# Semaphore waits that guard buffer reuse in the fused slot-attention and MoE kernel, and the counting of output stores

A Trainium2 kernel in raw Bass, reviewed for correctness before it was run.

## The reference

~~~python
import numpy as np
import jax
import jax.numpy as jnp
def _softmax(x, axis=-1):
    return jax.nn.softmax(x, axis=axis)
def _gelu(x):
    return jax.nn.gelu(x, approximate=True)
def _silu(x):
    return jax.nn.silu(x)
def _sigmoid(x):
    return jax.nn.sigmoid(x)
def _layernorm(x, axis=-1, eps=1e-05):
    m = jnp.mean(x, axis=axis, keepdims=True)
    v = jnp.var(x, axis=axis, keepdims=True)
    return (x - m) / jnp.sqrt(v + eps)
def _scatter_add(tgt, idx, src, axis=0):
    return tgt.at[idx].add(src)
def _segment_sum(src, seg, n):
    return jax.ops.segment_sum(src, seg, n)
kernel_name = 'mk_xattn_ffn_d1_seqx_r8_e52e14'
def setup_inputs(seed: int=0):
    np.random.seed(seed)
    _w = jnp.asarray
    def _rec_inputs():
        import jax
        import jax.numpy as jnp
        _rk = jax.random.key(seed)
        x = -9.806e-05 + 1 * jax.random.normal(jax.random.fold_in(_rk, 1), (32, 56, 128), jnp.float32)
        _lenS = 56 - jax.random.randint(jax.random.fold_in(_rk, 7), (32,), 0, max(1, 56 // 4) + 1, jnp.int32)
        _lenS2 = 1500 - jax.random.randint(jax.random.fold_in(_rk, 8), (32,), 0, max(1, 1500 // 4) + 1, jnp.int32)
        _ctx_1024P = jax.random.normal(jax.random.fold_in(_rk, 11), (32, 16, 128), jnp.float32)
        _ctx_1024c = jax.random.dirichlet(jax.random.fold_in(_rk, 511), 0.3 * jnp.ones((16,), jnp.float32), (32, 1500))
        _ctx_1024t = jnp.einsum('bsk,bkd->bsd', _ctx_1024c, _ctx_1024P)
        _ctx_1024t = _ctx_1024t * jax.lax.rsqrt(jnp.mean(jnp.square(_ctx_1024t)) + 1e-12) * 0.953939
        ctx_1024 = -1.52775e-05 + 0.999936 * (_ctx_1024t + 0.3 * jax.random.normal(jax.random.fold_in(_rk, 611), (32, 1500, 128), jnp.float32))
        return (x, ctx_1024)
    x, ctx_1024 = _rec_inputs()
    def _L0_xattn_setup():
        import jax, jax.numpy as jnp
        import numpy as np
        D = 128
        NUM_ITERS = 3
        EPS = 1e-06
        SCALE = D ** (-0.5)
        def rmsnorm(x, w, eps=EPS):
            return x * jax.lax.rsqrt(jnp.mean(x * x, axis=-1, keepdims=True) + eps) * w
        def gru_cell(x, h, wih, whh, bih, bhh):
            gx = x @ wih.T + bih
            gh = h @ whh.T + bhh
            xr, xz, xn = jnp.split(gx, 3, axis=-1)
            hr, hz, hn = jnp.split(gh, 3, axis=-1)
            r = jax.nn.sigmoid(xr + hr)
            z = jax.nn.sigmoid(xz + hz)
            n = jnp.tanh(xn + r * hn)
            return (1.0 - z) * n + z * h
        key = jax.random.key(seed)
        ks = jax.random.split(key, 8)
        B, K, M, d = (8, 64, 512, D)
        w_std = d ** (-0.5)
        return {'slots': jax.random.normal(ks[0], (B, K, d), jnp.float32), 'P': jax.random.normal(ks[1], (B, M, d), jnp.float32), 'Wq': jax.random.normal(ks[2], (d, d), jnp.float32) * w_std, 'Wk': jax.random.normal(ks[3], (d, d), jnp.float32) * w_std, 'Wv': jax.random.normal(ks[4], (d, d), jnp.float32) * w_std, 'gru_wih': jax.random.normal(ks[5], (3 * d, d), jnp.float32) * w_std, 'gru_whh': jax.random.normal(ks[6], (3 * d, d), jnp.float32) * w_std, 'gru_bih': jnp.zeros((3 * d,), jnp.float32), 'gru_bhh': jnp.zeros((3 * d,), jnp.float32), 'slot_norm_w': jnp.ones((d,), jnp.float32), 'input_norm_w': jnp.ones((d,), jnp.float32)}
    _L0_xattn_all = _L0_xattn_setup()
    _L0_xattn_in = {k: v for k, v in _L0_xattn_all.items() if k in ('Wq', 'Wk', 'Wv', 'gru_wih', 'gru_whh', 'gru_bih', 'gru_bhh', 'slot_norm_w', 'input_norm_w')}
    del _L0_xattn_all
    def _L0_ffn_setup():
        import jax, jax.numpy as jnp
        import numpy as np
        B, S, D, E, K = (4, 256, 128, 8, 2)
        H = 4 * D
        key = jax.random.key(seed)
        k0, k1, k2, k3 = jax.random.split(key, 4)
        x = jax.random.normal(k0, (B, S, D), dtype=jnp.float32)
        router_w = jax.random.normal(k1, (E, D), dtype=jnp.float32) * 0.02
        w1 = jax.random.normal(k2, (E, H, D), dtype=jnp.float32) * 0.02
        w2 = jax.random.normal(k3, (E, D, H), dtype=jnp.float32) * 0.02
        return {'x': x, 'router_w': router_w, 'w1': w1, 'w2': w2}
    _L0_ffn_all = _L0_ffn_setup()
    _L0_ffn_in = {k: v for k, v in _L0_ffn_all.items() if k in ('router_w', 'w1', 'w2')}
    del _L0_ffn_all
    return {'x': x, 'ctx_1024': ctx_1024, 'L0_xattn_Wq': _L0_xattn_in['Wq'], 'L0_xattn_Wk': _L0_xattn_in['Wk'], 'L0_xattn_Wv': _L0_xattn_in['Wv'], 'L0_xattn_gru_wih': _L0_xattn_in['gru_wih'], 'L0_xattn_gru_whh': _L0_xattn_in['gru_whh'], 'L0_xattn_gru_bih': _L0_xattn_in['gru_bih'], 'L0_xattn_gru_bhh': _L0_xattn_in['gru_bhh'], 'L0_xattn_slot_norm_w': _L0_xattn_in['slot_norm_w'], 'L0_xattn_input_norm_w': _L0_xattn_in['input_norm_w'], 'L0_ffn_router_w': _L0_ffn_in['router_w'], 'L0_ffn_w1': _L0_ffn_in['w1'], 'L0_ffn_w2': _L0_ffn_in['w2']}
def reference(x, ctx_1024, L0_xattn_Wq, L0_xattn_Wk, L0_xattn_Wv, L0_xattn_gru_wih, L0_xattn_gru_whh, L0_xattn_gru_bih, L0_xattn_gru_bhh, L0_xattn_slot_norm_w, L0_xattn_input_norm_w, L0_ffn_router_w, L0_ffn_w1, L0_ffn_w2):
    import jax
    import jax.numpy as jnp
    def _L0_xattn_ref(slots, P, Wq, Wk, Wv, gru_wih, gru_whh, gru_bih, gru_bhh, slot_norm_w, input_norm_w):
        import jax, jax.numpy as jnp
        import numpy as np
        D = 128
        NUM_ITERS = 3
        EPS = 1e-06
        SCALE = D ** (-0.5)
        def rmsnorm(x, w, eps=EPS):
            return x * jax.lax.rsqrt(jnp.mean(x * x, axis=-1, keepdims=True) + eps) * w
        def gru_cell(x, h, wih, whh, bih, bhh):
            gx = x @ wih.T + bih
            gh = h @ whh.T + bhh
            xr, xz, xn = jnp.split(gx, 3, axis=-1)
            hr, hz, hn = jnp.split(gh, 3, axis=-1)
            r = jax.nn.sigmoid(xr + hr)
            z = jax.nn.sigmoid(xz + hz)
            n = jnp.tanh(xn + r * hn)
            return (1.0 - z) * n + z * h
        Pn = rmsnorm(P, input_norm_w)
        k_proj = Pn @ Wk.T
        v_proj = Pn @ Wv.T
        for _ in range(NUM_ITERS):
            sn = rmsnorm(slots, slot_norm_w)
            q_proj = sn @ Wq.T
            scores = jnp.einsum('bkd,bmd->bkm', q_proj, k_proj) * SCALE
            attn = jax.nn.softmax(scores, axis=-2)
            attn = attn / (jnp.sum(attn, axis=-1, keepdims=True) + EPS)
            updates = jnp.einsum('bkm,bmd->bkd', attn, v_proj)
            slots = gru_cell(updates, slots, gru_wih, gru_whh, gru_bih, gru_bhh)
        return slots
    def _L0_ffn_ref(x, router_w, w1, w2):
        import jax, jax.numpy as jnp
        import numpy as np
        B, S, D, E, K = (4, 256, 128, 8, 2)
        H = 4 * D
        b, s, d = x.shape
        e = router_w.shape[0]
        logits = jnp.einsum('bsd,ed->bse', x, router_w)
        probs = jax.nn.softmax(logits, axis=-1)
        topk_vals, topk_idx = jax.lax.top_k(probs, K)
        x_flat = x.reshape(b * s, d)
        vals = topk_vals.reshape(b * s, K)
        idx = topk_idx.reshape(b * s, K)
        out = jnp.zeros_like(x_flat)
        for eid in range(e):
            w = jnp.sum(jnp.where(idx == eid, vals, jnp.zeros((), x.dtype)), axis=-1)
            h = jax.nn.gelu(x_flat @ w1[eid].T, approximate=False)
            y = h @ w2[eid].T
            out = out + w[:, None] * y
        return out.reshape(b, s, d)
    x = x + _L0_xattn_ref(_layernorm(x, axis=-1), ctx_1024, L0_xattn_Wq, L0_xattn_Wk, L0_xattn_Wv, L0_xattn_gru_wih, L0_xattn_gru_whh, L0_xattn_gru_bih, L0_xattn_gru_bhh, L0_xattn_slot_norm_w, L0_xattn_input_norm_w)
    x = x + _L0_ffn_ref(_layernorm(x, axis=-1), L0_ffn_router_w, L0_ffn_w1, L0_ffn_w2)
    return x
_drawn_inputs = setup_inputs
def setup_inputs(seed=0):
    import zlib
    import numpy as np
    out = dict(_drawn_inputs(seed))
    spreads = {'L0_xattn_gru_bih': (0.0, 0.1),
     'L0_xattn_gru_bhh': (0.0, 0.1),
     'L0_xattn_slot_norm_w': (1.0, 0.6),
     'L0_xattn_input_norm_w': (1.0, 0.2)}
    factors = {'L0_ffn_router_w': 6.592, 'L0_ffn_w1': 5.789, 'L0_ffn_w2': 5.736}
    for name, (base, spread) in spreads.items():
        noise = np.random.default_rng([zlib.crc32(name.encode()), seed]).standard_normal(out[name].shape)
        drawn = base * np.exp(spread * noise) if base else spread * noise
        out[name] = jnp.asarray(drawn.astype(out[name].dtype))
    for name, factor in factors.items():
        out[name] = (out[name] * factor).astype(out[name].dtype)
    return out
~~~

## The kernel before

This version passed the check below.

~~~python
from contextlib import ExitStack
import concourse.bass as bass
from concourse import mybir
from concourse.alu_op_type import AluOpType as ALU
ACT = mybir.ActivationFunctionType
F32 = mybir.dt.float32
AX_X = mybir.AxisListType.X
BATCH, SLOTS, D = 32, 56, 128
TOKENS = 1500
TP = 125
CHUNKS = TOKENS // TP
HALF = CHUNKS // 2
ITERS = 3
PAIR = 8
NPAIR = BATCH // PAIR
GROUP = PAIR // 2
GW = GROUP * SLOTS
PW = PAIR * SLOTS
ROWS = 2 * SLOTS
RT = PW // ROWS
STEPS = ITERS * PAIR
GSTEPS = ITERS * 2
PTILES = 3
PTW = TOKENS // PTILES
CPT = CHUNKS // PTILES
EXPERTS, HIDDEN = 8, 512
HC = HIDDEN // D
WTILES = EXPERTS
SCALE = float(D) ** -0.5
EPS_RMS, EPS_ATTN, EPS_LN = 1e-6, 1e-6, 1e-5
DMA = 16
XDMA_ROWS = 112
def slot_attention_moe(nc, x, ctx, wq, wk, wv, wih, whh, bih, bhh, slot_w, input_w, router, w1, w2, out):
    with ExitStack() as stack:
        def sb(name, shape, dt=F32):
            return stack.enter_context(nc.sbuf_tensor(name, shape, dt))
        def psum(name, shape):
            return stack.enter_context(nc.psum_tensor(name, shape, F32))
        def sem(name):
            return stack.enter_context(nc.semaphore(name))
        ctx_rows = sb("ctx_rows", [128, PAIR, CHUNKS, D])
        ctx_cols = sb("ctx_cols", [128, PAIR, TOKENS])
        square = sb("square", [128, 2, CHUNKS, D])
        ssq = sb("ssq", [128, 2, CHUNKS])
        ctx_ms = sb("ctx_ms", [128, 2, CHUNKS])
        ctx_rstd = sb("ctx_rstd", [128, 2, CHUNKS])
        shifted = sb("shifted", [128, 2, CHUNKS, SLOTS])
        attn = sb("attn", [128, 4, CHUNKS, SLOTS])
        top = sb("top", [128, 2, CHUNKS])
        den = sb("den", [128, 2, CHUNKS])
        rden = sb("rden", [128, 2, CHUNKS])
        h = sb("h", [128, 2, GW])
        qk = sb("qk", [128, 2, GW])
        h_sq = sb("h_sq", [128, GW])
        ln_ms = sb("ln_ms", [128, GW])
        h_rstd = sb("h_rstd", [128, GW])
        inv_sum = sb("inv_sum", [128, GW])
        upd = sb("upd", [128, GW])
        gates = sb("gates", [128, 2 * GW])
        npre = sb("npre", [128, GW])
        nexp = sb("nexp", [128, GW])
        cand = sb("cand", [128, GW])
        diff = sb("diff", [128, GW])
        x_in = sb("x_in", [ROWS, RT, D])
        acc = sb("acc", [ROWS, RT, D])
        normed = sb("normed", [ROWS, RT, D])
        stats = sb("stats", [ROWS, RT, 6])
        mv = sb("mv", [ROWS, RT, 2])
        row_var = sb("row_var", [ROWS, RT])
        row_rstd = sb("row_rstd", [ROWS, RT])
        ycols = sb("ycols", [128, PW])
        hidden = sb("hidden", [128, 2, HC, PW])
        w1_t = sb("w1_t", [128, EXPERTS, HIDDEN])
        w2_t = sb("w2_t", [128, EXPERTS, HC, D])
        stage = sb("stage", [128, 2, HC, D])
        router_raw = sb("router_raw", [EXPERTS, D])
        router_t = sb("router_t", [128, EXPERTS])
        wq_sb = sb("wq_sb", [128, D])
        wk_sb = sb("wk_sb", [128, D])
        wv_sb = sb("wv_sb", [128, D])
        gru_raw = sb("gru_raw", [128, 6, D])
        wih_t = sb("wih_t", [128, 3 * D])
        wx_t = sb("wx_t", [128, 3 * D])
        wh_t = sb("wh_t", [128, 3 * D])
        wqk = sb("wqk", [128, D])
        vec_raw = sb("vec_raw", [8, D])
        vec = sb("vec", [128, 8])
        key_scale = sb("key_scale", [128, 1])
        value_scale = sb("value_scale", [128, 1])
        neg_rz = sb("neg_rz", [128, 2])
        neg_2bn = sb("neg_2bn", [128, 1])
        ident = sb("ident", [128, 128])
        ones = sb("ones", [128, 128])
        eps_col = sb("eps_col", [128, 1])
        ssq_eps = sb("ssq_eps", [128, CHUNKS])
        var_eps = sb("var_eps", [ROWS, RT])
        spare = sb("spare", [128, 1])
        mhalf = sb("mhalf", [128, CHUNKS])
        rank = sb("rank", [ROWS, RT, EXPERTS])
        rs_z = sb("rs_z", [ROWS, RT, EXPERTS])
        rs_e = sb("rs_e", [ROWS, RT, EXPERTS])
        rs_p = sb("rs_p", [ROWS, RT, EXPERTS])
        rs_k = sb("rs_k", [ROWS, RT, EXPERTS])
        rs_1 = sb("rs_1", [ROWS, RT, EXPERTS])
        rs_q = sb("rs_q", [ROWS, RT, EXPERTS])
        rs_m = sb("rs_m", [ROWS, RT])
        mix = sb("mix", [ROWS, RT, EXPERTS])
        score_ps = psum("score_ps", [128, 4, 512])
        upd_ps = psum("upd_ps", [128, 2, 512])
        gru_ps = psum("gru_ps", [128, 2, 512])
        consts_ready = sem("consts_ready")
        wq_loaded, wk_loaded, wv_loaded = sem("wq_loaded"), sem("wk_loaded"), sem("wv_loaded")
        vec_loaded, gruw_loaded, router_loaded = sem("vec_loaded"), sem("gruw_loaded"), sem("router_loaded")
        stage_loaded = [sem("stage_loaded0"), sem("stage_loaded1")]
        ctx_loaded = [sem(f"ctx_loaded{b}") for b in range(PAIR)]
        x_loaded, out_stored = sem("x_loaded"), sem("out_stored")
        setup_mm, setup_copied = sem("setup_mm"), sem("setup_copied")
        wtile_turned, wtile_copied = sem("wtile_turned"), sem("wtile_copied")
        squared, ssq_ready, ctx_scaled = sem("squared"), sem("ssq_ready"), sem("ctx_scaled")
        ctx_turned, ctx_copied = sem("ctx_turned"), sem("ctx_copied")
        scores_ready, max_ready, shift_ready = sem("scores_ready"), sem("max_ready"), sem("shift_ready")
        exp_ready, den_ready, rden_ready = sem("exp_ready"), sem("den_ready"), sem("rden_ready")
        attn_ready, upd_ready, upd_normed = sem("attn_ready"), sem("upd_ready"), sem("upd_normed")
        gates_mm, gates_exp, npre_ready = sem("gates_mm"), sem("gates_exp"), sem("npre_ready")
        nexp_ready, cand_ready, h_ready = sem("nexp_ready"), sem("cand_ready"), sem("h_ready")
        h_squared, q_mm, h_rstd_ready, qk_ready = sem("h_squared"), sem("q_mm"), sem("h_rstd_ready"), sem("qk_ready")
        h_turned, x1_ready, var_ready, rstd_ready = sem("h_turned"), sem("x1_ready"), sem("var_ready"), sem("rstd_ready")
        normed_ready, normed_turned, cols_ready = sem("normed_ready"), sem("normed_turned"), sem("cols_ready")
        logits_ready, router_shift, router_exp = sem("logits_ready"), sem("router_shift"), sem("router_exp")
        up_ready, gelu_ready, down_ready, mixed = sem("up_ready"), sem("gelu_ready"), sem("down_ready"), sem("mixed")
        dve_order, act_order, pool_order = sem("dve_order"), sem("act_order"), sem("pool_order")
        LN_PER = 2
        def nth(i, per, n):
            return i * per + n
        def wait(eng, semaphore, value):
            if not (isinstance(value, int) and value <= 0):
                eng.wait_ge(semaphore, value)
        class Chain:
            def __init__(self, eng, semaphore):
                self.eng, self.semaphore, self.base, self.count = eng, semaphore, 0, 0
            def enter(self, base):
                self.base, self.count = base, 0
            def link(self, ins):
                self.count += 1
                ins.then_inc(self.semaphore, 1)
                self.eng.wait_ge(self.semaphore, self.base + self.count)
        def batch_of(i, b):
            return i * PAIR + b
        block = stack.enter_context(nc.Block())
        @block.sync
        def _(sp):
            def load_ctx(j, b):
                src = ctx[batch_of(j, b):batch_of(j, b) + 1] if isinstance(j, int) else ctx[bass.ds(batch_of(j, b), 1)]
                src = src.rearrange("o (p c) d -> p (o c) d", c=CHUNKS)
                sp.dma_start(ctx_rows[0:XDMA_ROWS, b], src[0:XDMA_ROWS]).then_inc(ctx_loaded[b], DMA)
                sp.dma_start(ctx_rows[XDMA_ROWS:TP, b], src[XDMA_ROWS:TP]).then_inc(ctx_loaded[b], DMA)
            def rows_of(t, j):
                j8 = t[j * PAIR:(j + 1) * PAIR] if isinstance(j, int) else t[bass.ds(j * PAIR, PAIR)]
                return j8.rearrange("(t b) k d -> (b k) t d", b=2)
            sp.dma_start(wq_sb[:], wq).then_inc(wq_loaded, DMA)
            sp.dma_start(wk_sb[:], wk).then_inc(wk_loaded, DMA)
            sp.dma_start(vec_raw[0:3, :], bih.rearrange("(g d) -> g d", d=D)).then_inc(vec_loaded, DMA)
            sp.dma_start(vec_raw[3:6, :], bhh.rearrange("(g d) -> g d", d=D)).then_inc(vec_loaded, DMA)
            sp.dma_start(vec_raw[6:7, :], slot_w.rearrange("(g d) -> g d", d=D)).then_inc(vec_loaded, DMA)
            sp.dma_start(vec_raw[7:8, :], input_w.rearrange("(g d) -> g d", d=D)).then_inc(vec_loaded, DMA)
            sp.dma_start(x_in[:], rows_of(x, 0)).then_inc(x_loaded, DMA)
            load_ctx(0, 0)
            sp.dma_start(wv_sb[:], wv).then_inc(wv_loaded, DMA)
            sp.dma_start(gru_raw[:, 0:3, :], wih.rearrange("(g p) d -> p g d", p=128)).then_inc(gruw_loaded, DMA)
            sp.dma_start(gru_raw[:, 3:6, :], whh.rearrange("(g p) d -> p g d", p=128)).then_inc(gruw_loaded, DMA)
            sp.dma_start(router_raw[:], router).then_inc(router_loaded, DMA)
            for b in range(1, PAIR):
                load_ctx(0, b)
            for t in range(2 * WTILES):
                if t >= 2:
                    sp.wait_ge(wtile_turned, t - 1)
                if t < WTILES:
                    src = w1[t].rearrange("(c p) d -> p c d", p=128)
                else:
                    src = w2[t - WTILES].rearrange("d (c p) -> d c p", p=128)
                sp.dma_start(stage[:, t % 2], src).then_inc(stage_loaded[t % 2], DMA)
            def body(i, more):
                if more:
                    for b in range(PAIR):
                        wait(sp, upd_ready, nth(i, STEPS, STEPS - PAIR + b + 1))
                        load_ctx(i + 1, b)
                    wait(sp, x1_ready, nth(i, 1, 1))
                    sp.dma_start(x_in[:], rows_of(x, i + 1)).then_inc(x_loaded, DMA)
                wait(sp, mixed, nth(i, EXPERTS, EXPERTS))
                sp.dma_start(rows_of(out, i), acc[:]).then_inc(out_stored, DMA)
            with sp.Fori(0, NPAIR - 1) as i:
                body(i, True)
            body(NPAIR - 1, False)
            sp.wait_ge(out_stored, DMA * NPAIR)
        @block.tensor
        def _(pe):
            def turn_ctx(j, b):
                wait(pe, ctx_scaled, nth(j, PAIR, b + 1))
                for t in range(PTILES):
                    n = PTILES * b + t
                    wait(pe, ctx_copied, nth(j, PTILES * PAIR, max(n - 1, 0)))
                    for c in range(CPT):
                        mm = pe.transpose(upd_ps[:, n % 2, c * TP:(c + 1) * TP],
                                          ctx_rows[0:TP, b, t * CPT + c, :], ident[0:TP, 0:TP])
                    mm.then_inc(ctx_turned, 1)
            def turn_normed(n):
                wait(pe, normed_ready, n)
                for t in range(RT):
                    mm = pe.transpose(gru_ps[:, 1, t * ROWS:(t + 1) * ROWS], normed[:, t, :],
                                      ident[0:ROWS, 0:ROWS])
                mm.then_inc(normed_turned, 1)
            def queries(i, n, g):
                wait(pe, h_squared, nth(i, GSTEPS, n + 1))
                pe.matmul(gru_ps[:, 0, 0:GW], ones[:, :], h_sq[:, :], start=True, stop=True)
                pe.matmul(gru_ps[:, 0, GW:2 * GW], wqk[:, :], h[:, g, :], start=True, stop=True).then_inc(q_mm, 1)
            def scores(i, s):
                b, g = s % PAIR, (s % PAIR) // GROUP
                if s % GROUP == 0:
                    wait(pe, qk_ready, nth(i, GSTEPS, s // GROUP + 1))
                if s < PAIR:
                    wait(pe, ctx_copied, nth(i, PTILES * PAIR, PTILES * (b + 1)))
                if s == 0:
                    wait(pe, gelu_ready, nth(i, EXPERTS * HC, 0))
                    wait(pe, mixed, nth(i, EXPERTS, 0))
                wait(pe, shift_ready, nth(i, STEPS, max(s - 1, 0)))
                for c in range(CHUNKS):
                    o = (c % HALF) * SLOTS
                    mm = pe.matmul(score_ps[0:TP, 2 * (s % 2) + c // HALF, o:o + SLOTS],
                                   ctx_cols[:, b, c * TP:(c + 1) * TP],
                                   qk[:, g, (b % GROUP) * SLOTS:(b % GROUP + 1) * SLOTS], start=True, stop=True)
                mm.then_inc(scores_ready, 1)
            def update(i, s):
                b, gs = s % PAIR, s // GROUP
                wait(pe, attn_ready, nth(i, STEPS, s + 1))
                if s % GROUP == 0:
                    wait(pe, upd_normed, nth(i, GSTEPS, max(gs - 1, 0)))
                o = (b % GROUP) * SLOTS
                for c in range(CHUNKS):
                    pe.matmul(upd_ps[:, gs % 2, o:o + SLOTS], ctx_rows[0:TP, b, c, :], attn[0:TP, s % 4, c, :],
                              start=(c == 0), stop=(c == CHUNKS - 1))
                for c in range(CHUNKS):
                    mm = pe.matmul(upd_ps[:, gs % 2, GW + o:GW + o + SLOTS], ones[0:TP, :], attn[0:TP, s % 4, c, :],
                                   start=(c == 0), stop=(c == CHUNKS - 1))
                mm.then_inc(upd_ready, 1)
            def gate_products(i, gs):
                g = gs % 2
                wait(pe, upd_normed, nth(i, GSTEPS, gs + 1))
                for part in range(2):
                    o = part * GW
                    pe.matmul(gru_ps[:, 0, o:o + GW], wx_t[:, part * D:(part + 1) * D], upd[:, :],
                              start=True, stop=False)
                    pe.matmul(gru_ps[:, 0, o:o + GW], wh_t[:, part * D:(part + 1) * D], h[:, g, :],
                              start=False, stop=True)
                pe.matmul(gru_ps[:, 1, 0:GW], wx_t[:, 2 * D:3 * D], upd[:, :], start=True, stop=True)
                pe.matmul(gru_ps[:, 1, GW:2 * GW], wh_t[:, 2 * D:3 * D], h[:, g, :],
                          start=True, stop=True).then_inc(gates_mm, 1)
            def up(i, e):
                for c in range(HC):
                    n = HC * e + c
                    wait(pe, gelu_ready, nth(i, EXPERTS * HC, max(n - 1, 0)))
                    pe.matmul(score_ps[:, n % 2, 0:PW], w1_t[:, e, c * D:(c + 1) * D], ycols[:, :],
                              start=True, stop=True).then_inc(up_ready, 1)
            def down(i, e):
                wait(pe, gelu_ready, nth(i, EXPERTS * HC, HC * (e + 1)))
                wait(pe, mixed, nth(i, EXPERTS, max(e - 1, 0)))
                for t in range(RT):
                    for c in range(HC):
                        mm = pe.matmul(score_ps[0:ROWS, 2 + e % 2, t * D:(t + 1) * D],
                                       hidden[:, e % 2, c, t * ROWS:(t + 1) * ROWS], w2_t[:, e, c, :],
                                       start=(c == 0), stop=(c == HC - 1))
                mm.then_inc(down_ready, 1)
            pe.wait_ge(consts_ready, 1)
            pe.wait_ge(vec_loaded, 4 * DMA)
            pe.transpose(gru_ps[:, 0, 0:8], vec_raw[:, :], ident[0:8, 0:8]).then_inc(setup_mm, 1)
            pe.wait_ge(wq_loaded, DMA)
            pe.wait_ge(wk_loaded, DMA)
            pe.matmul(score_ps[:, 0, 0:D], wq_sb[:, :], wk_sb[:, :], start=True, stop=True).then_inc(setup_mm, 1)
            turn_normed(1)
            pe.wait_ge(gruw_loaded, 2 * DMA)
            for side in range(2):
                for g in range(3):
                    mm = pe.transpose(score_ps[:, 1 + side, g * D:(g + 1) * D], gru_raw[:, 3 * side + g, :], ident[:, :])
                mm.then_inc(setup_mm, 1)
            pe.wait_ge(router_loaded, DMA)
            pe.transpose(score_ps[:, 3, 0:EXPERTS], router_raw[:, :], ident[0:EXPERTS, 0:EXPERTS]).then_inc(setup_mm, 1)
            pe.wait_ge(wv_loaded, DMA)
            pe.wait_ge(setup_copied, 5)
            pe.matmul(score_ps[:, 0, 0:3 * D], wv_sb[:, :], wih_t[:, :], start=True, stop=True).then_inc(setup_mm, 1)
            for b in range(PAIR):
                turn_ctx(0, b)
            pe.wait_ge(setup_copied, 6)
            for t in range(2 * WTILES):
                pe.wait_ge(stage_loaded[t % 2], DMA * (t // 2 + 1))
                if t >= 4:
                    pe.wait_ge(wtile_copied, t - 3)
                for c in range(HC):
                    mm = pe.transpose(score_ps[:, t % 4, c * D:(c + 1) * D], stage[:, t % 2, c, :], ident[:, :])
                mm.then_inc(wtile_turned, 1)
            def body(i, more):
                wait(pe, cols_ready, nth(i, LN_PER, 1))
                queries(i, 0, 0)
                wait(pe, qk_ready, nth(i, GSTEPS, 1))
                queries(i, 1, 1)
                for n in range(STEPS + 4):
                    gs, phase = divmod(n - 6, GROUP)
                    if n < STEPS:
                        scores(i, n)
                    if gs >= 0 and phase == 0:
                        gate_products(i, gs)
                    if 2 <= n < STEPS + 2:
                        update(i, n - 2)
                    if gs >= 0 and phase == 1 and gs < GSTEPS - 2:
                        queries(i, gs + 2, gs % 2)
                wait(pe, h_ready, nth(i, GSTEPS, GSTEPS))
                for t in range(RT):
                    cols = h[:, :, :].rearrange("p g w -> p (g w)")[:, t * ROWS:(t + 1) * ROWS]
                    mm = pe.transpose(gru_ps[0:ROWS, 0, t * D:(t + 1) * D], cols, ident[:, :])
                mm.then_inc(h_turned, 1)
                turn_normed(nth(i, LN_PER, 2))
                wait(pe, cols_ready, nth(i, LN_PER, 2))
                for t in range(RT):
                    mm = pe.matmul(gru_ps[0:ROWS, 0, t * EXPERTS:(t + 1) * EXPERTS],
                                   ycols[:, t * ROWS:(t + 1) * ROWS], router_t[:, :], start=True, stop=True)
                mm.then_inc(logits_ready, 1)
                if not isinstance(i, int) or i == 0:
                    pe.wait_ge(wtile_copied, 2 * WTILES)
                for e in range(EXPERTS):
                    up(i, e)
                    if e >= 1:
                        down(i, e - 1)
                        if more:
                            turn_ctx(i + 1, e - 1)
                    if more and e == 4:
                        turn_normed(nth(i + 1, LN_PER, 1))
                down(i, EXPERTS - 1)
                if more:
                    turn_ctx(i + 1, EXPERTS - 1)
            with pe.Fori(0, NPAIR - 1) as i:
                body(i, True)
            body(NPAIR - 1, False)
        @block.scalar
        def _(act):
            chain = Chain(act, act_order)
            PER = GSTEPS
            def square_ctx(j, b):
                wait(act, ctx_loaded[b], nth(j, 2 * DMA, 2 * DMA))
                wait(act, ssq_ready, nth(j, PAIR, max(b - 1, 0)))
                nc.scalar.activation(square[0:TP, b % 2], ctx_rows[0:TP, b], ACT.Square).then_inc(squared, 1)
            def copy_cols(dst, n):
                wait(act, normed_turned, n)
                nc.scalar.copy(dst, gru_ps[:, 1, 0:PW]).then_inc(cols_ready, 1)
            def square_h(i, n, g):
                nc.scalar.activation(h_sq[:, :], h[:, g, :], ACT.Square).then_inc(h_squared, 1)
            def rstd_h(i, n):
                wait(act, q_mm, nth(i, GSTEPS, n + 1))
                chain.link(nc.scalar.activation(ln_ms[:, :], gru_ps[:, 0, 0:GW], ACT.Ln,
                                                bias=eps_col[:, :], scale=1.0 / D))
                nc.scalar.activation(h_rstd[:, :], ln_ms[:, :], ACT.Exp, scale=-0.5).then_inc(h_rstd_ready, 1)
            act.preload_act_table(ACT.Ln)
            hflat = h[:, :, :].rearrange("p g w -> p (g w)")
            copy_cols(hflat, 1)
            for b in range(PAIR):
                square_ctx(0, b)
            for t in range(2 * WTILES):
                act.wait_ge(wtile_turned, t + 1)
                dst = w1_t[:, t, :] if t < WTILES else w2_t[:, t - WTILES].rearrange("p c d -> p (c d)")
                nc.scalar.copy(dst, score_ps[:, t % 4, :]).then_inc(wtile_copied, 1)
            def body(i, more):
                chain.enter(i * PER)
                act.preload_act_table(ACT.Ln)
                wait(act, cols_ready, nth(i, LN_PER, 1))
                for g in range(2):
                    square_h(i, g, g)
                    rstd_h(i, g)
                for n in range(STEPS + 4):
                    gs, phase = divmod(n - 6, GROUP)
                    if gs >= 0 and phase == 1:
                        wait(act, gates_mm, nth(i, GSTEPS, gs + 1))
                        for part in range(2):
                            nc.scalar.activation(gates[:, part * GW:(part + 1) * GW],
                                                 gru_ps[:, 0, part * GW:(part + 1) * GW], ACT.Exp,
                                                 bias=neg_rz[:, part:part + 1], scale=-1.0).then_inc(gates_exp, 1)
                        wait(act, npre_ready, nth(i, GSTEPS, gs + 1))
                        nc.scalar.activation(nexp[:, :], npre[:, :], ACT.Exp, bias=neg_2bn[:, :],
                                             scale=-2.0).then_inc(nexp_ready, 1)
                    if n < STEPS:
                        wait(act, shift_ready, nth(i, STEPS, n + 1))
                        wait(act, upd_ready, nth(i, STEPS, max(n - 3, 0)))
                        nc.scalar.activation(attn[0:TP, n % 4], shifted[0:TP, n % 2], ACT.Exp).then_inc(exp_ready, 1)
                    if gs >= 0 and phase == 1 and gs < GSTEPS - 2:
                        wait(act, h_ready, nth(i, GSTEPS, gs + 1))
                        square_h(i, gs + 2, gs % 2)
                        rstd_h(i, gs + 2)
                copy_cols(ycols[:, :], nth(i, LN_PER, 2))
                wait(act, router_shift, nth(i, 1, 1))
                nc.scalar.activation(rs_e[:], rs_z[:], ACT.Exp).then_inc(router_exp, 1)
                for e in range(EXPERTS):
                    for c in range(HC):
                        n = HC * e + c
                        wait(act, up_ready, nth(i, EXPERTS * HC, n + 1))
                        if c == 0:
                            wait(act, down_ready, nth(i, EXPERTS, max(e - 1, 0)))
                        nc.scalar.activation(hidden[:, e % 2, c, :], score_ps[:, n % 2, 0:PW],
                                             ACT.Gelu).then_inc(gelu_ready, 1)
                    if more:
                        square_ctx(i + 1, e)
                        if e == 4:
                            copy_cols(hflat, nth(i + 1, LN_PER, 1))
            with act.Fori(0, NPAIR - 1) as i:
                body(i, True)
            body(NPAIR - 1, False)
        @block.gpsimd
        def _(pool):
            chain = Chain(pool, pool_order)
            GRU_LINKS, CTX_LINKS, LN_LINKS = 2, 2, 1
            PRO = 3 + CTX_LINKS * PAIR + LN_LINKS
            PER = GRU_LINKS * GSTEPS + CTX_LINKS * PAIR + 2 * LN_LINKS
            def scale_ctx(j, b):
                r = b % 2
                wait(pool, ssq_ready, nth(j, PAIR, b + 1))
                chain.link(nc.gpsimd.tensor_tensor(ctx_ms[0:TP, r], ssq[0:TP, r], ssq_eps[0:TP, :], ALU.add))
                chain.link(nc.gpsimd.tensor_tensor(ctx_rstd[0:TP, r], ctx_ms[0:TP, r], mhalf[0:TP, :], ALU.pow))
                rows = ctx_rows[0:TP, b]
                nc.gpsimd.tensor_tensor(rows, rows, ctx_rstd[0:TP, r].unsqueeze(2).to_broadcast([TP, CHUNKS, D]),
                                        ALU.mult).then_inc(ctx_scaled, 1)
            def rstd_rows(n):
                wait(pool, var_ready, n)
                chain.link(nc.gpsimd.tensor_tensor(row_var[:, :], mv[:, :, 1], var_eps[:, :], ALU.add))
                nc.gpsimd.tensor_tensor(row_rstd[:, :], row_var[:, :], mhalf[0:ROWS, 0:RT], ALU.pow).then_inc(rstd_ready, 1)
            chain.link(nc.gpsimd.memset(ones[:, :], 1.0))
            chain.link(nc.gpsimd.affine_select(out=ident[:, :], in_=ones[:, :], compare_op=ALU.is_equal, fill=0.0,
                                               base=0, pattern=[[-1, 128]], channel_multiplier=1))
            nc.gpsimd.memset(eps_col[:, :], EPS_RMS)
            nc.gpsimd.memset(ssq_eps[:, :], D * EPS_RMS)
            nc.gpsimd.memset(var_eps[:, :], EPS_LN)
            for e in range(EXPERTS):
                nc.gpsimd.memset(rank[:, :, e], float(EXPERTS - e))
            chain.link(nc.gpsimd.memset(mhalf[:, :], -0.5))
            nc.gpsimd.memset(h_sq[:, 0:1], 0.0).then_inc(consts_ready, 1)
            rstd_rows(1)
            for b in range(PAIR):
                scale_ctx(0, b)
            def body(i, more):
                chain.enter(PRO + i * PER)
                for n in range(STEPS + 4):
                    gs, phase = divmod(n - 6, GROUP)
                    if gs >= 0 and phase == 1:
                        hg, z = h[:, gs % 2, :], gates[:, GW:2 * GW]
                        wait(pool, cand_ready, nth(i, GSTEPS, gs + 1))
                        chain.link(nc.gpsimd.tensor_tensor(diff[:, :], hg, cand[:, :], ALU.subtract))
                        chain.link(nc.gpsimd.tensor_tensor(diff[:, :], diff[:, :], z, ALU.mult))
                        nc.gpsimd.tensor_tensor(hg, diff[:, :], cand[:, :], ALU.add).then_inc(h_ready, 1)
                    if 1 <= n <= STEPS:
                        s = n - 1
                        wait(pool, rden_ready, nth(i, STEPS, s + 1))
                        a = attn[0:TP, s % 4]
                        nc.gpsimd.tensor_tensor(a, a, rden[0:TP, s % 2].unsqueeze(2).to_broadcast([TP, CHUNKS, SLOTS]),
                                                ALU.mult).then_inc(attn_ready, 1)
                rstd_rows(nth(i, LN_PER, 2))
                if more:
                    for e in range(EXPERTS):
                        scale_ctx(i + 1, e)
                        if e == 3:
                            rstd_rows(nth(i + 1, LN_PER, 1))
            with pool.Fori(0, NPAIR - 1) as i:
                body(i, True)
            body(NPAIR - 1, False)
        @block.vector
        def _(dve):
            chain = Chain(dve, dve_order)
            LN_LINKS, GRU_LINKS, ROUTER_LINKS = 1, 7, 17
            PRO = 1 + LN_LINKS
            PER = 2 * LN_LINKS + GRU_LINKS * GSTEPS + ROUTER_LINKS
            def sum_squares(j, b):
                wait(dve, squared, nth(j, PAIR, b + 1))
                wait(dve, ctx_scaled, nth(j, PAIR, max(b - 1, 0)))
                nc.vector.tensor_reduce(ssq[0:TP, b % 2], square[0:TP, b % 2], AX_X, ALU.add).then_inc(ssq_ready, 1)
            def copy_ctx(j, b):
                for t in range(PTILES):
                    n = PTILES * b + t
                    wait(dve, ctx_turned, nth(j, PTILES * PAIR, n + 1))
                    nc.vector.tensor_copy(ctx_cols[:, b, t * PTW:(t + 1) * PTW], upd_ps[:, n % 2, 0:PTW])\
                        .then_inc(ctx_copied, 1)
            def layernorm(src, n):
                for t in range(RT):
                    ins = nc.vector.bn_stats(stats[:, t, :], src[:, t, :])
                chain.link(ins)
                nc.vector.memset(spare[:, :], 0.0)
                for t in range(RT):
                    ins = nc.vector.bn_aggr(mv[:, t, :], stats[:, t, :])
                ins.then_inc(var_ready, 1)
                wait(dve, rstd_ready, n)
                for t in range(RT):
                    ins = nc.vector.tensor_scalar(normed[:, t, :], src[:, t, :], mv[:, t, 0:1], row_rstd[:, t:t + 1],
                                                  ALU.subtract, ALU.mult)
                ins.then_inc(normed_ready, 1)
            def make_qk(i, n, g):
                wait(dve, h_rstd_ready, nth(i, GSTEPS, n + 1))
                nc.vector.scalar_tensor_tensor(out=qk[:, g, :], in0=gru_ps[:, 0, GW:2 * GW], scalar=key_scale[:, :],
                                               in1=h_rstd[:, :], op0=ALU.mult, op1=ALU.mult).then_inc(qk_ready, 1)
            dve.wait_ge(setup_mm, 1)
            chain.link(nc.vector.tensor_copy(vec[:, :], gru_ps[:, 0, 0:8]))
            nc.vector.tensor_scalar(key_scale[:, :], vec[:, 7:8], SCALE * D ** 0.5, None, ALU.mult)
            nc.vector.tensor_scalar(value_scale[:, :], vec[:, 7:8], D ** 0.5, None, ALU.mult)
            nc.vector.scalar_tensor_tensor(out=neg_rz[:, :], in0=vec[:, 0:2], scalar=-1.0, in1=vec[:, 3:5],
                                           op0=ALU.mult, op1=ALU.subtract)
            nc.vector.tensor_scalar(neg_2bn[:, :], vec[:, 2:3], -2.0, None, ALU.mult).then_inc(setup_copied, 1)
            dve.wait_ge(setup_mm, 2)
            nc.vector.tensor_scalar(wqk[:, :], score_ps[:, 0, 0:D], vec[:, 6:7], None, ALU.mult).then_inc(setup_copied, 1)
            dve.wait_ge(x_loaded, DMA)
            layernorm(x_in, 1)
            dve.wait_ge(setup_mm, 3)
            nc.vector.tensor_copy(wih_t[:, :], score_ps[:, 1, 0:3 * D]).then_inc(setup_copied, 1)
            dve.wait_ge(setup_mm, 4)
            nc.vector.tensor_copy(wh_t[:, :], score_ps[:, 2, 0:3 * D]).then_inc(setup_copied, 1)
            dve.wait_ge(setup_mm, 5)
            nc.vector.tensor_copy(router_t[:, :], score_ps[:, 3, 0:EXPERTS]).then_inc(setup_copied, 1)
            dve.wait_ge(setup_mm, 6)
            nc.vector.tensor_scalar(wx_t[:, :], score_ps[:, 0, 0:3 * D], value_scale[:, :], None, ALU.mult)\
                .then_inc(setup_copied, 1)
            for b in range(PAIR + 1):
                if b < PAIR:
                    sum_squares(0, b)
                if b >= 1:
                    copy_ctx(0, b - 1)
            def router_weights(i):
                def wide(a):
                    return a.unsqueeze(2).to_broadcast([ROWS, RT, EXPERTS])
                logits = gru_ps[0:ROWS, 0, 0:RT * EXPERTS].rearrange("p (t e) -> p t e", e=EXPERTS)
                wait(dve, logits_ready, nth(i, 1, 1))
                chain.link(nc.vector.tensor_reduce(rs_m[:], logits, AX_X, ALU.max))
                nc.vector.tensor_tensor(rs_z[:], logits, wide(rs_m[:]), ALU.subtract).then_inc(router_shift, 1)
                wait(dve, router_exp, nth(i, 1, 1))
                chain.link(nc.vector.tensor_reduce(rs_m[:], rs_e[:], AX_X, ALU.add))
                chain.link(nc.vector.reciprocal(rs_m[:], rs_m[:]))
                chain.link(nc.vector.tensor_tensor(rs_p[:], rs_e[:], wide(rs_m[:]), ALU.mult))
                def largest(src, dst):
                    chain.link(nc.vector.tensor_reduce(rs_m[:], src[:], AX_X, ALU.max))
                    chain.link(nc.vector.tensor_tensor(rs_k[:], src[:], wide(rs_m[:]), ALU.is_equal))
                    chain.link(nc.vector.tensor_tensor(rs_k[:], rs_k[:], rank[:], ALU.mult))
                    chain.link(nc.vector.tensor_reduce(rs_m[:], rs_k[:], AX_X, ALU.max))
                    chain.link(nc.vector.tensor_tensor(dst[:], rs_k[:], wide(rs_m[:]), ALU.is_equal))
                largest(rs_p, rs_1)
                chain.link(nc.vector.scalar_tensor_tensor(out=rs_q[:], in0=rs_1[:], scalar=-2.0, in1=rs_p[:],
                                                          op0=ALU.mult, op1=ALU.add))
                largest(rs_q, rs_z)
                return rs_1, rs_z
            def body(i, more):
                chain.enter(PRO + i * PER)
                for g in range(2):
                    make_qk(i, g, g)
                for n in range(STEPS + 4):
                    gs, phase = divmod(n - 6, GROUP)
                    if gs >= 0 and phase == 1:
                        wait(dve, gates_exp, nth(i, 2 * GSTEPS, 2 * gs + 2))
                        chain.link(nc.vector.tensor_scalar(gates[:, :], gates[:, :], 1.0, None, ALU.add))
                        chain.link(nc.vector.reciprocal(gates[:, :], gates[:, :]))
                        chain.link(nc.vector.scalar_tensor_tensor(
                            out=npre[:, :], in0=gru_ps[:, 1, GW:2 * GW], scalar=vec[:, 5:6], in1=gates[:, 0:GW],
                            op0=ALU.add, op1=ALU.mult))
                        nc.vector.tensor_tensor(npre[:, :], gru_ps[:, 1, 0:GW], npre[:, :], ALU.add)\
                            .then_inc(npre_ready, 1)
                    if n < STEPS:
                        banks = score_ps[0:TP, 2 * (n % 2):2 * (n % 2) + 2, 0:HALF * SLOTS]\
                            .rearrange("p h (c k) -> p h c k", k=SLOTS)
                        wait(dve, scores_ready, nth(i, STEPS, n + 1))
                        nc.vector.tensor_reduce(top[0:TP, n % 2], banks, AX_X, ALU.max).then_inc(max_ready, 1)
                        wait(dve, max_ready, nth(i, STEPS, n + 1))
                        wait(dve, exp_ready, nth(i, STEPS, max(n - 1, 0)))
                        tops = top[0:TP, n % 2].rearrange("p (h c) -> p h c", h=2).unsqueeze(3)\
                            .to_broadcast([TP, 2, HALF, SLOTS])
                        nc.vector.tensor_tensor(shifted[0:TP, n % 2].rearrange("p (h c) k -> p h c k", h=2), banks,
                                                tops, ALU.subtract).then_inc(shift_ready, 1)
                    if gs >= 0 and phase == 0:
                        wait(dve, upd_ready, nth(i, STEPS, GROUP * (gs + 1)))
                        chain.link(nc.vector.tensor_scalar(inv_sum[:, :], upd_ps[:, gs % 2, GW:2 * GW], EPS_ATTN, None,
                                                           ALU.add))
                        chain.link(nc.vector.reciprocal(inv_sum[:, :], inv_sum[:, :]))
                        nc.vector.tensor_tensor(upd[:, :], upd_ps[:, gs % 2, 0:GW], inv_sum[:, :], ALU.mult)\
                            .then_inc(upd_normed, 1)
                    if gs >= 0 and phase == 1:
                        wait(dve, nexp_ready, nth(i, GSTEPS, gs + 1))
                        chain.link(nc.vector.tensor_scalar(cand[:, :], nexp[:, :], 1.0, None, ALU.add))
                        chain.link(nc.vector.reciprocal(cand[:, :], cand[:, :]))
                        nc.vector.tensor_scalar(cand[:, :], cand[:, :], 2.0, -1.0, ALU.mult, ALU.add)\
                            .then_inc(cand_ready, 1)
                    if 1 <= n <= STEPS:
                        s = n - 1
                        wait(dve, exp_ready, nth(i, STEPS, s + 1))
                        nc.vector.tensor_reduce(den[0:TP, s % 2], attn[0:TP, s % 4], AX_X, ALU.add).then_inc(den_ready, 1)
                        wait(dve, den_ready, nth(i, STEPS, s + 1))
                        wait(dve, attn_ready, nth(i, STEPS, max(s - 1, 0)))
                        nc.vector.reciprocal(rden[0:TP, s % 2], den[0:TP, s % 2]).then_inc(rden_ready, 1)
                    if gs >= 0 and phase == 1 and gs < GSTEPS - 2:
                        make_qk(i, gs + 2, gs % 2)
                wait(dve, h_turned, nth(i, 1, 1))
                wait(dve, out_stored, nth(i, DMA, 0))
                nc.vector.tensor_tensor(acc[:].rearrange("p t d -> p (t d)"), gru_ps[0:ROWS, 0, 0:RT * D],
                                        x_in[:].rearrange("p t d -> p (t d)"), ALU.add).then_inc(x1_ready, 1)
                wait(dve, x1_ready, nth(i, 1, 1))
                layernorm(acc, nth(i, LN_PER, 2))
                first, second = router_weights(i)
                chain.link(nc.vector.tensor_tensor(mix[:], first[:], second[:], ALU.add))
                chain.link(nc.vector.tensor_tensor(mix[:], mix[:], rs_p[:], ALU.mult))
                for e in range(EXPERTS + 1):
                    if more and e < EXPERTS:
                        sum_squares(i + 1, e)
                    if e >= 1:
                        wait(dve, down_ready, nth(i, EXPERTS, e))
                        if e >= 2:
                            wait(dve, mixed, nth(i, EXPERTS, e - 1))
                        for t in range(RT):
                            ins = nc.vector.scalar_tensor_tensor(
                                out=acc[:, t, :], in0=score_ps[0:ROWS, 2 + (e - 1) % 2, t * D:(t + 1) * D],
                                scalar=mix[:, t, e - 1:e], in1=acc[:, t, :], op0=ALU.mult, op1=ALU.add)
                        ins.then_inc(mixed, 1)
                        if more:
                            copy_ctx(i + 1, e - 1)
                    if more and e == 3:
                        wait(dve, x_loaded, nth(i + 1, DMA, DMA))
                        layernorm(x_in, nth(i + 1, LN_PER, 1))
            with dve.Fori(0, NPAIR - 1) as i:
                body(i, True)
            body(NPAIR - 1, False)
_INS = ['x', 'ctx_1024', 'L0_xattn_Wq', 'L0_xattn_Wk', 'L0_xattn_Wv', 'L0_xattn_gru_wih', 'L0_xattn_gru_whh',
        'L0_xattn_gru_bih', 'L0_xattn_gru_bhh', 'L0_xattn_slot_norm_w', 'L0_xattn_input_norm_w',
        'L0_ffn_router_w', 'L0_ffn_w1', 'L0_ffn_w2']
_OUT = ((32, 56, 128), 'float32')
def kernel(**inputs):
    import numpy as _np
    import concourse.bacc as _bacc
    from concourse import mybir as _mybir
    from concourse.bass_utils import run_bass_kernel_spmd as _run
    nc = _bacc.Bacc("TRN2", target_bir_lowering=False, num_devices=1)
    arrays, args = {}, []
    for name in _INS:
        a = _np.ascontiguousarray(inputs[name])
        arrays[f"in_{name}_dram"] = a
        args.append(nc.dram_tensor(f"in_{name}_dram", a.shape, _mybir.dt.from_np(a.dtype), kind="ExternalInput").ap())
    dt = _mybir.dt.from_np(_np.dtype(_OUT[1]))
    args.append(nc.dram_tensor("out_0_dram", _OUT[0], dt, kind="ExternalOutput").ap())
    slot_attention_moe(nc, *args)
    r = _run(nc, [arrays], core_ids=[0])
    return r.results[0]["out_0_dram"]
~~~

## The change

The edit separates two kinds of wait. Plain `wait` is now always emitted with a positive target. `wait_reuse` is emitted only from the point in a trip where a slot is reused within that trip, so no wait is spent on a target that is zero on the first trip and already implied on later ones. The store semaphore gets one credit of 16 at the start, so the guard on `acc` and the final drain both count from one rather than from zero.

~~~diff
--- before.py
+++ after.py
@@ -132,10 +132,12 @@
         LN_PER = 2
         def nth(i, per, n):
             return i * per + n
         def wait(eng, semaphore, value):
-            if not (isinstance(value, int) and value <= 0):
-                eng.wait_ge(semaphore, value)
+            eng.wait_ge(semaphore, value)
+        def wait_reuse(eng, semaphore, i, per, n):
+            if n >= 1:
+                eng.wait_ge(semaphore, nth(i, per, n))
         class Chain:
             def __init__(self, eng, semaphore):
                 self.eng, self.semaphore, self.base, self.count = eng, semaphore, 0, 0
             def enter(self, base):
@@ -190,16 +192,16 @@
                 sp.dma_start(rows_of(out, i), acc[:]).then_inc(out_stored, DMA)
             with sp.Fori(0, NPAIR - 1) as i:
                 body(i, True)
             body(NPAIR - 1, False)
-            sp.wait_ge(out_stored, DMA * NPAIR)
+            sp.wait_ge(out_stored, DMA * (NPAIR + 1))
         @block.tensor
         def _(pe):
             def turn_ctx(j, b):
                 wait(pe, ctx_scaled, nth(j, PAIR, b + 1))
                 for t in range(PTILES):
                     n = PTILES * b + t
-                    wait(pe, ctx_copied, nth(j, PTILES * PAIR, max(n - 1, 0)))
+                    wait_reuse(pe, ctx_copied, j, PTILES * PAIR, n - 1)
                     for c in range(CPT):
                         mm = pe.transpose(upd_ps[:, n % 2, c * TP:(c + 1) * TP],
                                           ctx_rows[0:TP, b, t * CPT + c, :], ident[0:TP, 0:TP])
                     mm.then_inc(ctx_turned, 1)
@@ -218,12 +220,9 @@
                 if s % GROUP == 0:
                     wait(pe, qk_ready, nth(i, GSTEPS, s // GROUP + 1))
                 if s < PAIR:
                     wait(pe, ctx_copied, nth(i, PTILES * PAIR, PTILES * (b + 1)))
-                if s == 0:
-                    wait(pe, gelu_ready, nth(i, EXPERTS * HC, 0))
-                    wait(pe, mixed, nth(i, EXPERTS, 0))
-                wait(pe, shift_ready, nth(i, STEPS, max(s - 1, 0)))
+                wait_reuse(pe, shift_ready, i, STEPS, s - 1)
                 for c in range(CHUNKS):
                     o = (c % HALF) * SLOTS
                     mm = pe.matmul(score_ps[0:TP, 2 * (s % 2) + c // HALF, o:o + SLOTS],
                                    ctx_cols[:, b, c * TP:(c + 1) * TP],
@@ -232,9 +231,9 @@
             def update(i, s):
                 b, gs = s % PAIR, s // GROUP
                 wait(pe, attn_ready, nth(i, STEPS, s + 1))
                 if s % GROUP == 0:
-                    wait(pe, upd_normed, nth(i, GSTEPS, max(gs - 1, 0)))
+                    wait_reuse(pe, upd_normed, i, GSTEPS, gs - 1)
                 o = (b % GROUP) * SLOTS
                 for c in range(CHUNKS):
                     pe.matmul(upd_ps[:, gs % 2, o:o + SLOTS], ctx_rows[0:TP, b, c, :], attn[0:TP, s % 4, c, :],
                               start=(c == 0), stop=(c == CHUNKS - 1))
@@ -256,14 +255,14 @@
                           start=True, stop=True).then_inc(gates_mm, 1)
             def up(i, e):
                 for c in range(HC):
                     n = HC * e + c
-                    wait(pe, gelu_ready, nth(i, EXPERTS * HC, max(n - 1, 0)))
+                    wait_reuse(pe, gelu_ready, i, EXPERTS * HC, n - 1)
                     pe.matmul(score_ps[:, n % 2, 0:PW], w1_t[:, e, c * D:(c + 1) * D], ycols[:, :],
                               start=True, stop=True).then_inc(up_ready, 1)
             def down(i, e):
                 wait(pe, gelu_ready, nth(i, EXPERTS * HC, HC * (e + 1)))
-                wait(pe, mixed, nth(i, EXPERTS, max(e - 1, 0)))
+                wait_reuse(pe, mixed, i, EXPERTS, e - 1)
                 for t in range(RT):
                     for c in range(HC):
                         mm = pe.matmul(score_ps[0:ROWS, 2 + e % 2, t * D:(t + 1) * D],
                                        hidden[:, e % 2, c, t * ROWS:(t + 1) * ROWS], w2_t[:, e, c, :],
@@ -343,9 +342,9 @@
             chain = Chain(act, act_order)
             PER = GSTEPS
             def square_ctx(j, b):
                 wait(act, ctx_loaded[b], nth(j, 2 * DMA, 2 * DMA))
-                wait(act, ssq_ready, nth(j, PAIR, max(b - 1, 0)))
+                wait_reuse(act, ssq_ready, j, PAIR, b - 1)
                 nc.scalar.activation(square[0:TP, b % 2], ctx_rows[0:TP, b], ACT.Square).then_inc(squared, 1)
             def copy_cols(dst, n):
                 wait(act, normed_turned, n)
                 nc.scalar.copy(dst, gru_ps[:, 1, 0:PW]).then_inc(cols_ready, 1)
@@ -384,9 +383,9 @@
                         nc.scalar.activation(nexp[:, :], npre[:, :], ACT.Exp, bias=neg_2bn[:, :],
                                              scale=-2.0).then_inc(nexp_ready, 1)
                     if n < STEPS:
                         wait(act, shift_ready, nth(i, STEPS, n + 1))
-                        wait(act, upd_ready, nth(i, STEPS, max(n - 3, 0)))
+                        wait_reuse(act, upd_ready, i, STEPS, n - 3)
                         nc.scalar.activation(attn[0:TP, n % 4], shifted[0:TP, n % 2], ACT.Exp).then_inc(exp_ready, 1)
                     if gs >= 0 and phase == 1 and gs < GSTEPS - 2:
                         wait(act, h_ready, nth(i, GSTEPS, gs + 1))
                         square_h(i, gs + 2, gs % 2)
@@ -398,9 +397,9 @@
                     for c in range(HC):
                         n = HC * e + c
                         wait(act, up_ready, nth(i, EXPERTS * HC, n + 1))
                         if c == 0:
-                            wait(act, down_ready, nth(i, EXPERTS, max(e - 1, 0)))
+                            wait_reuse(act, down_ready, i, EXPERTS, e - 1)
                         nc.scalar.activation(hidden[:, e % 2, c, :], score_ps[:, n % 2, 0:PW],
                                              ACT.Gelu).then_inc(gelu_ready, 1)
                     if more:
                         square_ctx(i + 1, e)
@@ -472,9 +471,9 @@
             PRO = 1 + LN_LINKS
             PER = 2 * LN_LINKS + GRU_LINKS * GSTEPS + ROUTER_LINKS
             def sum_squares(j, b):
                 wait(dve, squared, nth(j, PAIR, b + 1))
-                wait(dve, ctx_scaled, nth(j, PAIR, max(b - 1, 0)))
+                wait_reuse(dve, ctx_scaled, j, PAIR, b - 1)
                 nc.vector.tensor_reduce(ssq[0:TP, b % 2], square[0:TP, b % 2], AX_X, ALU.add).then_inc(ssq_ready, 1)
             def copy_ctx(j, b):
                 for t in range(PTILES):
                     n = PTILES * b + t
@@ -497,8 +496,9 @@
             def make_qk(i, n, g):
                 wait(dve, h_rstd_ready, nth(i, GSTEPS, n + 1))
                 nc.vector.scalar_tensor_tensor(out=qk[:, g, :], in0=gru_ps[:, 0, GW:2 * GW], scalar=key_scale[:, :],
                                                in1=h_rstd[:, :], op0=ALU.mult, op1=ALU.mult).then_inc(qk_ready, 1)
+            dve.sem_inc(out_stored, DMA)
             dve.wait_ge(setup_mm, 1)
             chain.link(nc.vector.tensor_copy(vec[:, :], gru_ps[:, 0, 0:8]))
             nc.vector.tensor_scalar(key_scale[:, :], vec[:, 7:8], SCALE * D ** 0.5, None, ALU.mult)
             nc.vector.tensor_scalar(value_scale[:, :], vec[:, 7:8], D ** 0.5, None, ALU.mult)
@@ -565,9 +565,9 @@
                             .rearrange("p h (c k) -> p h c k", k=SLOTS)
                         wait(dve, scores_ready, nth(i, STEPS, n + 1))
                         nc.vector.tensor_reduce(top[0:TP, n % 2], banks, AX_X, ALU.max).then_inc(max_ready, 1)
                         wait(dve, max_ready, nth(i, STEPS, n + 1))
-                        wait(dve, exp_ready, nth(i, STEPS, max(n - 1, 0)))
+                        wait_reuse(dve, exp_ready, i, STEPS, n - 1)
                         tops = top[0:TP, n % 2].rearrange("p (h c) -> p h c", h=2).unsqueeze(3)\
                             .to_broadcast([TP, 2, HALF, SLOTS])
                         nc.vector.tensor_tensor(shifted[0:TP, n % 2].rearrange("p (h c) k -> p h c k", h=2), banks,
                                                 tops, ALU.subtract).then_inc(shift_ready, 1)
@@ -588,14 +588,14 @@
                         s = n - 1
                         wait(dve, exp_ready, nth(i, STEPS, s + 1))
                         nc.vector.tensor_reduce(den[0:TP, s % 2], attn[0:TP, s % 4], AX_X, ALU.add).then_inc(den_ready, 1)
                         wait(dve, den_ready, nth(i, STEPS, s + 1))
-                        wait(dve, attn_ready, nth(i, STEPS, max(s - 1, 0)))
+                        wait_reuse(dve, attn_ready, i, STEPS, s - 1)
                         nc.vector.reciprocal(rden[0:TP, s % 2], den[0:TP, s % 2]).then_inc(rden_ready, 1)
                     if gs >= 0 and phase == 1 and gs < GSTEPS - 2:
                         make_qk(i, gs + 2, gs % 2)
                 wait(dve, h_turned, nth(i, 1, 1))
-                wait(dve, out_stored, nth(i, DMA, 0))
+                wait(dve, out_stored, nth(i, DMA, DMA))
                 nc.vector.tensor_tensor(acc[:].rearrange("p t d -> p (t d)"), gru_ps[0:ROWS, 0, 0:RT * D],
                                         x_in[:].rearrange("p t d -> p (t d)"), ALU.add).then_inc(x1_ready, 1)
                 wait(dve, x1_ready, nth(i, 1, 1))
                 layernorm(acc, nth(i, LN_PER, 2))
~~~

## The check

The check is the build for the chip, then a run in the instruction-level simulator with its race detector on. The run must end, and the outputs must be finite and agree with the reference within bounds. The ways it can end:

A. it passes
B. a data race: two accesses to the same memory (SBUF, PSUM or DRAM) that nothing orders, a PSUM bank conflict among them
C. a semaphore race: a wait that different increments can meet, or an increment or clear that is not ordered with a wait and can change what the wait sees
D. deadlock or hang: instructions wait on each other for ever, whether the build finds the cycle, the simulator stops, or the run times out
E. NaN or inf turns up in an output or on the way
F. wrong values: finite, but they differ from the reference by more than the check allows
G. a read of memory that was never written or still holds another tile's data, or an access out of bounds
H. the build refuses the kernel: no space, an operand or instruction that the hardware rules do not allow, or a check of the builder such as low-precision accumulation
I. the chip stops the program with an error

## The review, before the run

**What is lost.** For `n >= 1` every `wait_reuse` target equals the old one. Where `n <= 0`, the old code still waited for `i * per` in trips 1 to 3, so that cross-trip edge is gone. Each one needs another ordering path.

**PE, `scores(i, 0)` and `scores(i, 1)`: the riskiest place.**
- The explicit `gelu_ready` and `mixed` waits are deleted.
- `scores(i, 0)` writes `score_ps` banks 0 and 1, last read by the Gelu of trip i-1. `down(i-1, 7)` already waited for `HC * (e + 1)` = 32 Gelus of that trip, so PE is past them.
- `scores(i, 1)` writes banks 2 and 3, last read by the DVE mixes of experts 6 and 7. Nothing names `mixed` any more.
- PE does run `wait(pe, qk_ready, nth(i, GSTEPS, 1))` before the second `queries`. That increment comes from `make_qk(i, 0, 0)`, which follows the last mix and `copy_ctx(i, 7)` in DVE order. `qk_ready` rises 2 + 4 = 6 per trip, so target 6i+1 can only be met by that instruction.
- Reliance on in-order completion within an engine is not new. `layernorm` increments only on its last of four instructions, and `update(i, 0)` already depended on it against `copy_ctx`.
- On trip 0, the `wtile` copies out of `score_ps` precede ACT's first `h_squared`, which PE waits for.

**Other PE waits.**
- `turn_ctx(i+1, 0)`: the old target 24(i+1) was already reached by `scores(i, 7)`. The last reads of `upd_ps` by normalisation are covered by `upd_normed` 6i+6 in `gate_products(i, 5)`.
- `update`, gs 0 and 1: the earlier normalisations were seen in the previous trip. The last context copies are covered by `qk_ready`.
- `up`, n 0 and 1, and `down`, e 0 and 1: shifts 22 and 23 are behind `attn_ready` 24i+24, awaited in `update(i, 23)`. The earlier mixes are behind `qk_ready`.

**ACT.**
- `square`, b 0 and 1: earlier `sum_squares` reads precede the DVE shifts of the same trip, which ACT awaited through `shift_ready`.
- `attn` slots 0 to 3: PE updates 20 to 23 of the previous trip precede its `up_ready`, awaited by the Gelus. n=4 still waits for 24i+1.
- `hidden` slots 0 and 1: `down(i-1, 7)` precedes `q_mm` 6i+1 on PE, which `rstd_h` awaits.

**DVE.**
- `ssq` slots: `copy_ctx` awaited `ctx_turned`, which PE raised after `ctx_scaled`, so Pool's reads are done.
- `shifted` slots: the `den` reductions awaited `exp_ready` up to 24 in the previous trip.
- `rden` slots: the last normalisation awaited `upd_ready` 24, which follows `attn_ready` 24.

**`out_stored`.**
- `dve.sem_inc(out_stored, DMA)` gives 16. Store i adds 16 after `mixed`.
- DVE waits for 16, 32, 48 and 64 on trips 0 to 3. These are the credit plus exactly i stores.
- Store i cannot help meet the trip-i wait, because it is issued only after that trip's mixes.
- SP drains at `DMA * (NPAIR + 1)` = 80 = 16 + 4·16, so there is no hang and no early exit.
- This is now the only semaphore with two kinds of incrementer. The DVE increment precedes every store through `mixed`, so the two are ordered. The Trainium skill's "DMA: Bandwidth & Descriptors" page advises dedicating a DMA semaphore and having it at zero on first DMA use. The credit departs from that advice, leaving a small chance of a builder or semaphore-checker complaint.

**Plain `wait`.** It no longer skips targets at or below zero. Every remaining call adds at least 1: `b + 1`, `n + 1`, `STEPS - PAIR + b + 1`, and `e - 1` under `e >= 2`. No static zero wait appears.

**Unchanged.** Shapes, access patterns, matmul start flags, activation functions and numerics are untouched. Nothing new is read before it is written. Chain counts are untouched, since no link was added or removed.

**Least trust.** The DVE credit on a DMA semaphore deserves the least trust, followed by banks 2 and 3 in `scores(i, 1)`, now ordered only through `qk_ready`.

Chances: A 0.86, B 0.04, C 0.04, D 0.01, E 0.005, F 0.01, G 0.005, H 0.025, I 0.005.

Forecast: A

## The result

The version passed the check.

## Which parts matter

Each of these was run through the same check:

- the change without its part at lines 201 to 236 (from `wait(pe, ctx_copied, nth(j, PTILES * PAIR, max(n - 1, 0)))`) of the kernel before: passed the check
- the change without its part at lines 347 to 402 (from `wait(act, ssq_ready, nth(j, PAIR, max(b - 1, 0)))`) of the kernel before: passed the check

## Why

The change drops waits whose targets a longer path already guarantees, and it moves the store count by one credit. `wait_reuse` emits the old target when `n >= 1`. When `n <= 0` the old target was `i * per`, so only edges between trips could be lost.

**Score banks at the start of a trip.** `scores(i, 1)` writes banks 2 and 3 of `score_ps`, last read by the mixes of experts 6 and 7. With `wait(pe, mixed, nth(i, EXPERTS, 0))` gone, one edge left is `wait(pe, qk_ready, nth(i, GSTEPS, 1))`. `qk_ready` rises by 6 a trip, so 6i+1 can only come from `make_qk(i, 0, 0)`. That instruction stands after the last mix in DVE code.

Banks 0 and 1 are safe because `down(i-1, 7)` waited for all 32 Gelus of its trip. On trip 0 the last weight-tile copies stand before `square_h` in ACT code, and PE waits for `h_squared`. A second path gives the same order: the last tile of `turn_ctx(i, 7)` waits for `ctx_copied` 24i+22, which `copy_ctx(i, 7)` raises after the last mix in DVE code.

**Update banks.** `turn_ctx(i+1, 0)` overwrites `upd_ps` with no reuse wait on its first two tiles. The last normalisations were seen through `upd_normed` 6i+6 in `gate_products(i, 5)`. `update(i, 0)` is ordered after the last context copies by `qk_ready` and `attn_ready`. The old `upd_normed` target never covered those copies.

**ACT and DVE slots.**
- The first two `square` writes of trip i follow `shift_ready` 24i+24. DVE raises it after the older `sum_squares` reads.
- `attn` slots 0 to 3 follow PE's updates 20 to 23 through `up_ready`, and `hidden` follows `down(i-1, 7)` through `q_mm` 6i+1.
- `shifted` follows the last `exp_ready` awaited for `den`.
- `ssq` follows `ctx_turned`, which PE raises after `ctx_scaled`.
- `rden` follows `upd_ready`, which PE raises after `attn_ready`.

A threshold of `n >= 2` in `wait_reuse` would have let `scores(i, 2)` overwrite banks that DVE still reads (not run).

**Store count.** `dve.sem_inc(out_stored, DMA)` gives 16, and each of the four stores adds 16. DVE waits for 16, 32, 48 and 64 before it rewrites `acc`, which is the credit plus i finished stores. SP ends at 16 · 5 = 80. Store i cannot help meet the wait of trip i, because SP issues it after `mixed`, which DVE raises only past that wait.

Three slips here would each matter (none run):
- Without the credit, DVE stops at `out_stored` 16 on trip 0, ahead of its mixes. SP's first store waits for those mixes, so neither moves.
- With the credit but the old target, the guard on `acc` is one store short.
- With the credit but a final wait of 64, SP could finish with the last store in flight.

**What the runs decide.** Both runs with a part left out passed: the part from `turn_ctx` through `update` on PE, and the part from `square_ctx` through the Gelu waits on ACT. The waits that those runs put back, the ones for `n <= 0` and the two explicit ones in `scores`, are therefore neither needed for this check nor harmful to it. In both runs some static calls give `nth(0, ..., 0)` to the new `wait`, which has no guard. By the code a wait for zero is then emitted, and the check accepted it.

**Not settled.** No run isolates the credit, the DVE slot waits, or the waits in `up` and `down`. The runs also do not show which of several overlapping edges the race detector used.

## On a chip

The race detector accepted orderings in which one increment stands for earlier instructions of the same engine, such as `qk_ready` or `ctx_copied` for the last mix's read of `score_ps`; no chip run is shown. The Trainium skill's "PSUM — Partial Sum Buffer" page supports this in part, since it calls the VectorE queue strictly FIFO, but it also says that access by two engines at once to one bank and quadrant raises an error on silicon. The Trainium skill's "DMA: Bandwidth & Descriptors" page says that a DMA semaphore must be 0 at its first DMA use. Here it stands at 16 by then, and nothing run here shows how a chip treats that.

## The review in hindsight

The review forecast A, and the check agreed. The deciding step was to list every edge lost when `n <= 0` and to find another path for each. For the riskiest place it wrote "target 6i+1 can only be met by that instruction", which closes banks 2 and 3 by a count and by DVE code order. The pass itself shows that the check did not need the dropped waits; the two runs with the PE and ACT parts left out show that putting those back does no harm.

The `out_stored` count was also worked out in full: 16, 32, 48, 64 and 80. The credit was named as the least trusted place, and it passed. The review was right that "No static zero wait appears". The runs with a part left out suggest such a wait would have been accepted anyway. One slip: the review called banks 2 and 3 "now ordered only through `qk_ready`", but `ctx_copied` 24i+22, awaited in `turn_ctx(i, 7)`, orders them too.

## What to carry to other kernels

When a change removes waits that matter only between trips, list each buffer's last user in the previous trip. Then look for a wait ahead of the new write whose target only an instruction behind that user can reach, and check that being behind it also means that the user has finished, which need not hold between DMAs on one queue. A starting credit on a DMA semaphore goes against the "DMA: Bandwidth & Descriptors" page's wording that it must be 0 at its first DMA use, so do not take it as safe on a chip from this check. Where a semaphore does get a credit, check that every waiter on it moves by the same amount, the final drain included, and that the current trip's own increment cannot meet the current trip's wait. A wait that can be put back without changing the result was redundant for the check, but that does not show which remaining edge carries the order.
